# A change to a kernel

A Trainium2 kernel in raw Bass. Each change is traced through the code before it is run; then its result is given, and at the end why.

## The inputs

From the reference program:

~~~python
kernel_name = 'mk_lm_tower_d2_tok_ids256_r4_a35104'
~~~

The reference program's inputs, by name, type and shape:

~~~text
x: int32 [16, 512]
itok_BS_0_255: int32 [16, 512]
itok_BS_0_511: int32 [16, 512]
itok_BS_0_127: int32 [16, 512]
itok_BS_0_63: int32 [16, 512]
itok_BS_0_3: int32 [16, 512]
L0_tok_E_et: float32 [64, 16]
L0_tok_E_fc: float32 [64, 16]
L0_tok_E_sc: float32 [128, 16]
L0_tok_E_of: float32 [128, 16]
L0_tok_E_tt: float32 [64, 16]
L0_tok_E_rc: float32 [4, 16]
L0_tok_W: float32 [64, 96]
L0_tok_b: float32 [64]
L0_tok_gamma: float32 [64]
L0_tok_beta: float32 [64]
L0_attn_fwd_log_real: float32 [64]
L0_attn_fwd_imag: float32 [64]
L0_attn_fwd_log_Delta: float32 [64]
L0_attn_fwd_B_real: float32 [64, 64]
L0_attn_fwd_B_imag: float32 [64, 64]
L0_attn_fwd_C_real: float32 [64, 64]
L0_attn_fwd_C_imag: float32 [64, 64]
L0_attn_fwd_D: float32 [64]
L0_attn_bwd_log_real: float32 [64]
L0_attn_bwd_imag: float32 [64]
L0_attn_bwd_log_Delta: float32 [64]
L0_attn_bwd_B_real: float32 [64, 64]
L0_attn_bwd_B_imag: float32 [64, 64]
L0_attn_bwd_C_real: float32 [64, 64]
L0_attn_bwd_C_imag: float32 [64, 64]
L0_attn_bwd_D: float32 [64]
L0_ffn_Wq_pk: float32 [64, 512]
L0_ffn_pk_keys: float32 [2, 64, 8, 32]
L0_ffn_Wq: float32 [64, 512]
L0_ffn_keys_table: float32 [32768, 64]
L0_ffn_values_table: float32 [32768, 64]
L0_ffn_Wo: float32 [512, 64]
L1_attn_qkv_w: float32 [64, 192]
L1_attn_qkv_b: float32 [192]
L1_attn_proj_w: float32 [64, 64]
L1_attn_proj_b: float32 [64]
L1_ffn_router_w: float32 [8, 64]
L1_ffn_w1: float32 [8, 64, 64]
L1_ffn_b1: float32 [8, 64]
L1_ffn_w2: float32 [8, 64, 64]
L1_ffn_b2: float32 [8, 64]
~~~

## The kernel

This version passes the check below. Parts that the changes do not touch are left out, as marked.

~~~python
from contextlib import ExitStack
import concourse.bass as bass
from concourse import mybir
F32 = mybir.dt.float32
F16 = mybir.dt.float16
BF16 = mybir.dt.bfloat16
I32 = mybir.dt.int32
ALU = mybir.AluOpType
ACT = mybir.ActivationFunctionType
AX = mybir.AxisListType
P = 128
B, S, D = 16, 512, 64
TT = S // P
# ... lines 14 to 18 left out
EMB = 96
# ... lines 20 to 29 left out
EXPERTS = 8
class Chain:
# ... lines 32 to 38 left out
    def link(self, ins):
        self.add(ins)
        self.wait()
def hold(eng, sem):
    eng.sem_inc(sem, 1)
def bcast(ap, shape):
    return ap.broadcast_to(shape)
def program(nc, io, out, phases=9):
    with ExitStack() as ctx:
        def sb(name, shape, dt=F32, scope=ctx):
            return scope.enter_context(nc.sbuf_tensor(name, shape, dt))
        bank = [ctx.enter_context(nc.psum_tensor(f"bank{i}", [P, 512], F32)) for i in range(8)]
        k = {
            "sb": sb, "bank": bank,
            "h": sb("h", [P, NT, D]),
            "cen": sb("cen", [P, NT, D]),
            "rstd": sb("rstd", [P, NT]),
            "ident": sb("ident", [P, P]),
        }
        with ExitStack() as ssm:
            k["ssm"] = {
                "inw": sb("ssm_inw", [D, 2, 2, P], scope=ssm),
                "outw": sb("ssm_outw", [P, 2, 2, D], scope=ssm),
                "skip": sb("ssm_skip", [D, 2, D], scope=ssm),
# ... lines 63 to 83 left out
def prepare(nc, io, k):
    bank, ssm = k["bank"], k["ssm"]
    with ExitStack() as c:
        def sb(name, shape, dt=F32):
            return c.enter_context(nc.sbuf_tensor(name, shape, dt))
        def sem(name):
            return c.enter_context(nc.semaphore(name))
# ... lines 91 to 93 left out
        ones = sb("ones", [EMB, EMB])
# ... lines 95 to 131 left out
        def _(pe):
            pe.wait_ge(loaded, NLOAD)
            pe.wait_ge(act_need, 3)
            nc.tensor.matmul(bank[0][0:EMB, 0:1], ones[:], colsum[:, 0:1], start=True, stop=True).then_inc(pe_done, 1)
# ... lines 136 to 147 left out
        def _(e):
# ... lines 149 to 151 left out
            def tt(o, a, b, op):
                ch.link(V.tensor_tensor(o, a, b, op))
            def ts(o, a, s1, s2, op0, op1=None):
                ch.link(V.tensor_scalar(o, a, s1, s2, op0, op1) if op1 is not None else V.tensor_scalar(o, a, s1, s2, op0))
# ... lines 156 to 171 left out
            V.memset(ones[:], 1.0).then_inc(act_need, 1)
# ... lines 173 to 177 left out
            ch.link(V.reciprocal(colsum[:, 3:4], colsum[:, 2:3]))
# ... lines 179 to 183 left out
            tt(tern[:], tern[:], wt[0:EMB, :], ALU.subtract)
# ... lines 185 to 187 left out
            ch.link(V.tensor_copy(k["rowtab"][:], bank[1][:, 0:4 * D].rearrange("p (c d) -> p c d", c=4)))
# ... lines 189 to 203 left out
            ch.link(V.reciprocal(v(DEN), v(DEN)))
# ... lines 205 to 210 left out
            tt(v(CR), v(T0), v(T1), ALU.subtract)
# ... lines 212 to 216 left out
            for d in range(2):
                ts(g[:, d, 0, :], bx[:, d, 1, :], q[:, SCI, d:d + 1], -1.0, ALU.mult, ALU.mult)
                ch.link(V.scalar_tensor_tensor(g[:, d, 0, :], bx[:, d, 0, :], q[:, CR, d:d + 1], g[:, d, 0, :],
                                               ALU.mult, ALU.add))
                ts(g[:, d, 1, :], bx[:, d, 1, :], q[:, SCR, d:d + 1], None, ALU.mult)
                ch.link(V.scalar_tensor_tensor(g[:, d, 1, :], bx[:, d, 0, :], q[:, CI, d:d + 1], g[:, d, 1, :],
# ... lines 223 to 225 left out
                ts(ssm["skip"][:, d, :], k["ident"][0:D, 0:D], dx[:, d:d + 1], None, ALU.mult)
            V.memset(ssm["cos"][:, :, 0:1], 1.0).then_inc(act_need, 1)
            e.wait_ge(act_need, 5)
            ch.link(V.memset(ssm["sin"][:, :, 0:1], 0.0))
            ch.link(V.memset(ssm["decay"][:], 1.0))
# ... lines 231 to 233 left out
            while n < S:
                for d in range(2):
# ... lines 236 to 239 left out
                    ch.link(V.tensor_scalar(tmp[:, 1, 0:n], old_c, sn, None, ALU.mult))
                    ch.add(V.scalar_tensor_tensor(new_c, old_c, cs, tmp[:, 0, 0:n], ALU.mult, ALU.subtract))
                    ch.link(V.scalar_tensor_tensor(new_s, old_s, cs, tmp[:, 1, 0:n], ALU.mult, ALU.add))
                n *= 2
                if n < S:
# ... lines 245 to 247 left out
                    tt(v(CS), v(T0), v(T1), ALU.subtract)
# ... lines 249 to 251 left out
            ch.link(V.tensor_copy(ssm["inw"][:], bank[2][0:D, :].rearrange("p (d j s) -> p d j s", d=2, j=2)))
def embed(nc, io, k):
    bank, h = k["bank"], k["h"]
    with ExitStack() as c:
        def sb(name, shape, dt=F32):
            return c.enter_context(nc.sbuf_tensor(name, shape, dt))
        def sem(name):
            return c.enter_context(nc.semaphore(name))
# ... lines 260 to 268 left out
        def _(sp):
            sp.dma_start(rowid[:], io["rowid"]).then_inc(row_ready, 16)
            def load(b, j):
                for chn, parts in VOCAB.items():
                    for which, first, n in parts:
                        sp.dma_start(ids[first:first + n, j, chn, :],
                                     bcast(io[names[which]][bass.ds(b, 1), :], [n, S])).then_inc(ids_ready[j], 16)
# ... lines 276 to 282 left out
        def _(e):
            e.wait_ge(row_ready, 16)
            e.sem_inc(z_used, 2)
# ... lines 286 to 306 left out
        def _(act):
            with act.Fori(0, B // 2) as i:
                for j in range(2):
                    act.wait_ge(z_ready, 2 * i + j + 1)
                    nc.scalar.activation(h[:, bass.ds((2 * i + j) * TT, TT), :],
                                         bank[j][:, 0:TT * D].rearrange("p (t d) -> p t d", t=TT),
                                         ACT.Copy).then_inc(z_used, 1)
def statistics(nc, k, tag, affine=None):
    h, cen, rstd = k["h"], k["cen"], k["rstd"]
    Q = 4
    N = NT // Q
    with ExitStack() as c:
        def sb(name, shape, dt=F32):
            return c.enter_context(nc.sbuf_tensor(f"{tag}_{name}", shape, dt))
        def sem(name):
            return c.enter_context(nc.semaphore(f"{tag}_{name}"))
# ... lines 323 to 325 left out
        dve, centred, squared, var, std, loaded = (sem(x) for x in ("dve", "cen", "sq", "var", "std", "ld"))
# ... lines 327 to 332 left out
        def _(act):
            for i in range(Q):
                s = slice(i * N, (i + 1) * N)
                act.wait_ge(centred, i + 1)
                nc.scalar.activation(sq[:, s, :], cen[:, s, :], ACT.Square).then_inc(squared, 1)
            for i in range(Q):
                s = slice(i * N, (i + 1) * N)
# ... lines 340 to 342 left out
        def _(e):
            V = nc.vector
            ch = Chain(e, dve)
            for i in range(Q):
                s = slice(i * N, (i + 1) * N)
                ch.link(V.tensor_reduce(st[:, 0, s], h[:, s, :], AX.X, ALU.add))
                ch.link(V.tensor_scalar(st[:, 0, s], st[:, 0, s], 1.0 / D, None, ALU.mult))
                V.tensor_tensor(cen[:, s, :], h[:, s, :], bcast(st[:, 0, s].unsqueeze(2), [P, N, D]),
                                ALU.subtract).then_inc(centred, 1)
            for i in range(Q):
                s = slice(i * N, (i + 1) * N)
                e.wait_ge(squared, i + 1)
                ch.link(V.tensor_reduce(st[:, 0, s], sq[:, s, :], AX.X, ALU.add))
                V.tensor_scalar(st[:, 0, s], st[:, 0, s], 1.0 / D, EPS, ALU.mult, ALU.add).then_inc(var, 1)
            for i in range(Q):
                s = slice(i * N, (i + 1) * N)
                e.wait_ge(std, i + 1)
                ch.link(V.reciprocal(rstd[:, s], st[:, 1, s]))
                if affine is not None:
# ... lines 362 to 364 left out
                    ch.link(V.tensor_tensor(h[:, s, :], cen[:, s, :], bcast(rstd[:, s].unsqueeze(2), [P, N, D]), ALU.mult))
                    ch.link(V.tensor_tensor(h[:, s, :], h[:, s, :], bcast(gb[:, 0:1, :], [P, N, D]), ALU.mult))
                    ch.link(V.tensor_tensor(h[:, s, :], h[:, s, :], bcast(gb[:, 1:2, :], [P, N, D]), ALU.add))
# ... lines 368 to 370 left out
def ssm_layer(nc, io, k):
    bank, h, cen, rstd, ssm = k["bank"], k["h"], k["cen"], k["rstd"], k["ssm"]
    with ExitStack() as c:
        def sb(name, shape, dt=F32):
            return c.enter_context(nc.sbuf_tensor(f"s_{name}", shape, dt))
        def sem(name):
            return c.enter_context(nc.semaphore(f"s_{name}"))
        stage = sb("stage", [P, 2, TT, D])
# ... lines 379 to 384 left out
        staged, turned_t, xs_ready, u_ready, u_used, parts, sums, scanned, backed, y_ready, y_used, added = (
            sem(x) for x in ("staged", "tr", "xs", "u", "uused", "parts", "sums", "scan", "back", "y", "yused", "added"))
        held = sem("held")
# ... lines 388 to 391 left out
        def _(pe):
            def transposes(g, j):
                pe.wait_ge(staged, g + 1)
                hold(pe, held)
                for t in range(TT):
                    last = nc.tensor.transpose(bank[0][0:D, t * P:(t + 1) * P], stage[:, j, t, :], k["ident"][:])
# ... lines 398 to 405 left out
            def outputs(g, j):
                pe.wait_ge(y_used, g + 1)
                pe.wait_ge(backed, 4 * g + 4)
                for d in range(2):
                    for t in range(TT):
                        o = bank[5 + j][:, (d * TT + t) * D:(d * TT + t + 1) * D]
                        s = slice(t * P, (t + 1) * P)
                        nc.tensor.matmul(o, back[:, j, d, 0, s], ssm["outw"][:, d, 0, :], start=True, stop=False)
                        nc.tensor.matmul(o, back[:, j, d, 1, s], ssm["outw"][:, d, 1, :], start=False, stop=False)
                        last = nc.tensor.matmul(o, xs[:, j, s], ssm["skip"][:, d, :], start=False, stop=True)
# ... lines 416 to 427 left out
        def _(act):
# ... lines 429 to 431 left out
            act.sem_inc(y_used, 2)
            copy(0, 0)
            copy(1, 1)
            with act.Fori(0, B // 2) as i:
                for j in range(2):
# ... lines 437 to 439 left out
                    nc.scalar.activation(act_out[:, bass.ds(g, 1), :, :],
# ... lines 441 to 443 left out
        def _(pool):
            pool.sem_inc(sums, 1)
# ... lines 446 to 456 left out
            s = slice(0, B // 4)
            pool.wait_ge(y_used, B + 2)
            hs = h[:, 0:NT // 4, :].rearrange("p (b t) d -> p b (t d)", b=B // 4)
            for d in range(2):
                pool.wait_ge(added, d)
                nc.gpsimd.tensor_tensor(hs, hs, act_out[:, s, d, :], ALU.add).then_inc(added, 1)
        @block.vector
        def _(e):
            V = nc.vector
            def to_stage(g, j):
                e.wait_ge(turned_t, g - 1)
                at = bass.ds(g % B * TT, TT) if not isinstance(g, int) else slice(g * TT, (g + 1) * TT)
                V.tensor_tensor(stage[:, j], cen[:, at, :], bcast(rstd[:, at].unsqueeze(2), [P, TT, D]),
                                ALU.mult).then_inc(staged, 1)
            e.sem_inc(u_used, 4)
            for g in range(2):
                V.tensor_tensor(stage[:, g], cen[:, g * TT:(g + 1) * TT, :],
                                bcast(rstd[:, g * TT:(g + 1) * TT].unsqueeze(2), [P, TT, D]), ALU.mult).then_inc(staged, 1)
            with e.Fori(0, B // 2) as i:
                for j in range(2):
# ... lines 477 to 485 left out
                    to_stage(g + 2, j)
# ... lines 487 to 498 left out
def product_key_layer(nc, io, k):
    with ExitStack() as c:
        def sb(name, shape, dt=F32):
            return c.enter_context(nc.sbuf_tensor(f"k_{name}", shape, dt))
# ... lines 503 to 511 left out
def merge_keys(nc, io, k, t):
    bank = k["bank"]
    with ExitStack() as c:
        def sb(name, shape, dt=F32):
            return c.enter_context(nc.sbuf_tensor(f"m_{name}", shape, dt))
        def sem(name):
            return c.enter_context(nc.semaphore(f"m_{name}"))
# ... lines 519 to 539 left out
def turn_tokens(nc, k, tag, xt):
    bank, cen, rstd = k["bank"], k["cen"], k["rstd"]
    with ExitStack() as c:
        def sem(name):
            return c.enter_context(nc.semaphore(f"{tag}_{name}"))
        stage = c.enter_context(nc.sbuf_tensor(f"{tag}_stage", [P, 2, TT, D], F32))
        staged, turned, copied, held = sem("staged"), sem("turned"), sem("copied"), sem("held")
        block = c.enter_context(nc.Block())
        @block.vector
        def _(e):
            e.sem_inc(turned, 2)
            with e.Fori(0, B // 2) as i:
                for j in range(2):
                    g = 2 * i + j
                    at = bass.ds(g * TT, TT)
                    e.wait_ge(turned, g + 1)
                    nc.vector.tensor_tensor(stage[:, j], cen[:, at, :], bcast(rstd[:, at].unsqueeze(2), [P, TT, D]),
                                            ALU.mult).then_inc(staged, 1)
        @block.tensor
        def _(pe):
            with pe.Fori(0, B // 2) as i:
                for j in range(2):
                    g = 2 * i + j
                    pe.wait_ge(copied, g + 1)
                    pe.wait_ge(staged, g + 1)
                    hold(pe, held)
                    for x in range(TT):
                        last = nc.tensor.transpose(bank[j][0:D, x * P:(x + 1) * P], stage[:, j, x, :], k["ident"][:])
                    last.then_inc(turned, 1)
        @block.scalar
        def _(act):
            act.sem_inc(copied, 2)
            with act.Fori(0, B // 2) as i:
                for j in range(2):
                    g = 2 * i + j
                    act.wait_ge(turned, g + 3)
                    nc.scalar.activation(xt[0:D, bass.ds(g * S, S)], bank[j][0:D, :], ACT.Copy).then_inc(copied, 1)
def candidates():
    runs, at, a = [], 0, 0
# ... lines 579 to 585 left out
def memory_turns(nc, io, k, t):
# ... lines 587 to 598 left out
    with ExitStack() as c:
        def sb(name, shape, dt=F32):
            return c.enter_context(nc.sbuf_tensor(f"k_{name}", shape, dt))
        def sem(name):
            return c.enter_context(nc.semaphore(f"k_{name}"))
# ... lines 604 to 638 left out
        S_ = {x: sem(x) for x in (
            "ready", "table0", "table1", "consts", "masks", "zeroed", "staged", "scores", "sscopy", "ranked", "cands", "offsets",
            "zsummed", "abready", "abturned", "hi", "lo", "pieces", "zready", "exp", "weight", "product", "kvcopy",
            "qready", "qcopy", "zrow", "zrcopy", "zbcast", "kready", "vproj", "vready", "sim", "peaked", "prob",
            "probt", "ptcopy", "attout", "added", "dve", "held", "peheld")}
# ... lines 644 to 646 left out
        def _(sp):
# ... lines 648 to 650 left out
            def load(head, j):
                cols = bass.ds(head * JT * P, JT * P)
# ... lines 653 to 666 left out
        def _(pool):
            G = nc.gpsimd
            for x in (zi, kvs, qs):
                G.memset(x[:], 0.0).then_inc(s["zeroed"], 1)
            def stage(n, j):
                if isinstance(n, int):
                    at, hd = slice(0, S), slice(0, 1)
                else:
                    at, hd = bass.ds(n % B * S, S), bass.ds(n // B % H, 1)
                G.tensor_copy(xs[:, j, :], t["xt"][:, at]).then_inc(s["staged"], 1)
                G.tensor_copy(wqs[:, j:j + 1, :], t["wq"][:, hd, :]).then_inc(s["staged"], 1)
            def combine(n):
                pool.wait_ge(s["ranked"], 2 * TT * (n + 1))
                G.tensor_tensor(under[:], best[:], bcast(best[:, :, :, 0:1], [P, 2, TT, TOPK]), ALU.subtract).then_inc(s["cands"], 1)
                pool.wait_ge(s["cands"], CANDS * n + 1)
                for a, m, cnt, at in RUNS:
                    o = cand[:, :, at:at + m * cnt].rearrange("p t (m c) -> p t m c", m=m)
                    G.tensor_tensor(o, bcast(under[:, 0, :, a:a + m].unsqueeze(3), [P, TT, m, cnt]),
                                    bcast(under[:, 1, :, 0:cnt].unsqueeze(2), [P, TT, m, cnt]), ALU.add).then_inc(s["cands"], 1)
            stage(0, 0)
            combine(0)
            def body(n, j, tb, b, hd, i):
                pool.wait_ge(s["qready"], n + 1)
                stage(n + 1, 1 - j)
# ... lines 691 to 693 left out
        def _(pe):
            T = nc.tensor
            def scores(n, j):
                pe.wait_ge(s["staged"], 2 * n + 2)
                pe.wait_ge(s["pieces"], 2 * n)
                hd = 0 if isinstance(n, int) else bass.ds(n // B % H, 1)
                rhs = t["keyw"][:, 0:1, :] if isinstance(n, int) else t["keyw"][:, hd, :]
                for x in range(TT):
                    last = T.matmul(SC[:, x * P:(x + 1) * P], xs[:, j, x * P:(x + 1) * P], rhs, start=True, stop=True)
                last.then_inc(s["scores"], 1)
            def turn_pieces(n, r):
# ... lines 705 to 708 left out
                hold(pe, s["peheld"])
                for bb in range(2):
                    for x in range(TT):
                        at = bb * S + x * P
                        last = T.transpose(SC16[:, at:at + P], halves[:, x, 2 * r + bb:2 * r + bb + 2].rearrange("p b q k -> p (b q k)"), ident16[:])
                last.then_inc(s["abturned"], 1)
            def pair_scores(n, jp, j):
# ... lines 716 to 719 left out
                T.matmul(Z[jp % 4][:], sel[:, jp // (JT // 4) % 2, jp % (JT // 4), :], pieces[:, j, jp // (JT // 4), :],
                         start=True, stop=True).then_inc(s["zready"], 1)
            def product(n, jp, tb, i):
# ... lines 723 to 726 left out
                last = T.matmul(KV[:], table[:, tb, jp, :], wt[:, jp % 4, :], start=(jp == 0), stop=(jp == JT - 1))
# ... lines 728 to 730 left out
            def query(n, j):
                pe.wait_ge(s["prob"], 4 * n + 4)
                hold(pe, s["peheld"])
                T.matmul(X[0:D, :], wqs[:, j, :], xs[:, j, :], start=True, stop=True).then_inc(s["qready"], 1)
            def zinv_row(n, j):
                pe.wait_ge(s["added"], 4 * n + 1)
                hold(pe, s["peheld"])
                T.transpose(Y[0:TT, 0:P], zi[:, 1 - j, :], ident[:]).then_inc(s["zrow"], 1)
            def zinv_spread(n):
                pe.wait_ge(s["zrcopy"], n + 1)
                hold(pe, s["peheld"])
                for x in range(TT):
                    last = T.matmul(Y[0:D, x * P:(x + 1) * P], selz[:, x, :], zr[:], start=True, stop=True)
                last.then_inc(s["zbcast"], 1)
            def value_project(n):
                pe.wait_ge(s["kready"], n + 1)
                hold(pe, s["peheld"])
                hd = (n + (H * B - 1)) // B % H
                for x in range(TT):
                    last = T.matmul(Y[:, x * D:(x + 1) * D], kvs[0:D, x * P:(x + 1) * P], t["wo"][:, bass.ds(hd, 1), :],
                                    start=True, stop=True)
                last.then_inc(s["vproj"], 1)
            def value_project_last():
                pe.wait_ge(s["kready"], N + 1)
                for x in range(TT):
                    last = T.matmul(Y[:, x * D:(x + 1) * D], kvs[0:D, x * P:(x + 1) * P], t["wo"][:, H - 1, :],
                                    start=True, stop=True)
                last.then_inc(s["vproj"], 1)
            def sim(n, it):
# ... lines 760 to 764 left out
                if it:
                    T.matmul(X[:, 0:w - P], qs[:, it * P:w], ks[:, 0:w - P], start=True, stop=True)
                T.matmul(X[:, w - P:w], qs[:, it * P:w], ks[:, w - P:w], start=True, stop=False)
                T.matmul(X[:, w - P:w], identb[:], cmask[:], start=False, stop=True).then_inc(s["sim"], 1)
            def prob_turn(n, it):
                if it == 0:
                    pe.wait_ge(s["vready"], n + 1)
                else:
                    pe.wait_ge(s["added"], 4 * n + it + 1)
                pe.wait_ge(s["prob"], 4 * n + it + 1)
                for x in range(it + 1):
                    last = T.transpose(Y[:, x * P:(x + 1) * P], pr[:, it % 2, x * P:(x + 1) * P], ident[:])
                last.then_inc(s["probt"], 1)
            def att_out(n, it):
                pe.wait_ge(s["ptcopy"], 4 * n + it + 1)
                for x in range(it + 1):
                    last = T.matmul(Y[:, 0:D], pt[:, x * P:(x + 1) * P], vp[:, x, :], start=(x == 0), stop=(x == it))
                last.then_inc(s["attout"], 1)
            for x in ("qready", "probt", "attout"):
                pe.sem_inc(s[x], 1)
# ... lines 785 to 828 left out
        def _(act):
# ... lines 830 to 864 left out
            for x in ("kvcopy", "qcopy"):
                act.sem_inc(s[x], 1)
# ... lines 867 to 911 left out
        def _(e):
            V = nc.vector
            ch = Chain(e, s["dve"])
            def rank(n, x):
                if x == 0:
                    e.wait_ge(s["sscopy"], n + 1)
                    e.wait_ge(s["cands"], CANDS * n)
                    hold(e, s["held"])
# ... lines 920 to 922 left out
                hold(e, s["held"])
# ... lines 924 to 926 left out
                hold(e, s["held"])
                for a in range(2):
                    V.max(best[:, a, x, 8:16], rest[:, x, a, :]).then_inc(s["ranked"], 1)
            def select(n, xs_):
                if xs_[0] == 0:
                    e.wait_ge(s["cands"], CANDS * (n + 1))
                    e.wait_ge(s["zsummed"], 4 * n)
                    hold(e, s["held"])
# ... lines 935 to 937 left out
                hold(e, s["held"])
# ... lines 939 to 941 left out
                hold(e, s["held"])
# ... lines 943 to 945 left out
            def offsets(n):
                ch.link(V.tensor_scalar(sm[:, 0, :], final[:, :, TOPK - 1], -(1.0 + 2.0 ** -20), 2.0 ** -16, ALU.mult, ALU.add))
                V.tensor_scalar(sm[:, 1, :], sm[:, 0, :], CAP, -SHIFT, ALU.min, ALU.add).then_inc(s["offsets"], 1)
            def parts(n):
                e.wait_ge(s["hi"], n)
                k2 = NK // 2
                for a, out, src in ((0, ab[:, :, 0:3:2, :], ss[:, :, 0, :]), (0, ab[:, :, 4:5, :], ss[:, :, 0, 0:k2]),
                                    (1, ab[:, :, 1:4:2, :], ss[:, :, 1, :])):
                    m = out.shape[2]
                    ch.add(V.tensor_tensor(out, src.rearrange("p t (b k) -> p t b k", b=m),
                                           bcast(best[:, a, :, 0:1].unsqueeze(3), [P, TT, m, k2]), ALU.subtract))
                ch.wait()
                e.wait_ge(s["offsets"], n + 1)
                ch.link(V.tensor_tensor(ab[:, :, 1:4:2, :], ab[:, :, 1:4:2, :],
                                        bcast(sm[:, 1, :].unsqueeze(2).unsqueeze(3), [P, TT, 2, k2]), ALU.add))
# ... lines 961 to 964 left out
            def low(n):
                e.wait_ge(s["hi"], n + 1)
                v = halves[:].rearrange("p t b q k -> p (t b) q k")
                V.tensor_tensor(v[:, :, 1, :], ab[:].rearrange("p t b k -> p (t b) k"), v[:, :, 0, :],
                                ALU.subtract).then_inc(s["lo"], 1)
# ... lines 970 to 979 left out
            def scale_values(n, j):
                e.wait_ge(s["vproj"], n + 1)
                V.tensor_tensor(vp[:], Y[:, 0:TT * D].rearrange("p (t d) -> p t d", t=TT),
                                bcast(zi[:, 1 - j, :].unsqueeze(2), [P, TT, D]), ALU.mult).then_inc(s["vready"], 1)
# ... lines 984 to 987 left out
            def att_add(n, it):
# ... lines 989 to 992 left out
                if isinstance(n, int):
                    at = h[:, (B - 1) * TT + it, :]
                    V.scalar_tensor_tensor(at, Y[:, 0:D], rinv[:, it:it + 1], at, ALU.mult, ALU.add).then_inc(s["added"], 1)
                else:
                    at = h[:, bass.ds((n + (B - 1)) % B * TT + it, 1), :]
                    V.scalar_tensor_tensor(at, Y[:, 0:D].unsqueeze(1), rinv[:, it:it + 1], at, ALU.mult,
                                           ALU.add).then_inc(s["added"], 1)
            e.sem_inc(s["weight"], 4)
            e.sem_inc(s["product"], 4)
            e.sem_inc(s["added"], 1)
            e.sem_inc(s["ready"], 1)
# ... lines 1004 to 1059 left out
def window_attention(nc, io, k):
    bank, h, cen, rstd, ident = k["bank"], k["h"], k["cen"], k["rstd"], k["ident"]
    XT, QK, VAL, S0, S1, PT, OUT, TAIL = bank
    NW = S // W
    with ExitStack() as c:
        def sb(name, shape, dt=F32):
            return c.enter_context(nc.sbuf_tensor(f"w_{name}", shape, dt))
        def sem(name):
            return c.enter_context(nc.semaphore(f"w_{name}"))
# ... lines 1069 to 1073 left out
        stage = sb("stage", [P, TT, D])
# ... lines 1075 to 1086 left out
        loaded, ones, staged, turned, xs_ready, qk_ready, q_ready, k_ready, kblk_ready, v_ready, vblk_ready, scored, \
            lowered, exped, pturned, pt_ready, o_ready, o_scaled, oturned, ot_ready, projected, added, dve, held = (
                sem(x) for x in ("loaded", "ones", "staged", "turned", "xs", "qk", "q", "k", "kblk", "v", "vblk", "scored",
                                 "lowered", "exped", "pturned", "pt", "o", "oscaled", "oturned", "ot", "proj", "added",
                                 "dve", "held"))
# ... lines 1092 to 1097 left out
        def _(pe):
            T = nc.tensor
            def turn_in(g):
                pe.wait_ge(staged, g + 1)
                pe.wait_ge(xs_ready, g)
                hold(pe, held)
                for x in range(TT):
                    last = T.transpose(XT[0:D, x * P:(x + 1) * P], stage[:, x, :], ident[:])
                last.then_inc(turned, 1)
            def queries_keys(g):
                pe.wait_ge(xs_ready, g + 1)
                pe.wait_ge(k_ready, g)
                hold(pe, held)
                T.matmul(QK[:], wqk[:], xs[:, :, 0, :], start=True, stop=True).then_inc(qk_ready, 1)
            def values(g):
                pe.wait_ge(vblk_ready, g)
                hold(pe, held)
                for w in range(NW):
                    last = T.matmul(VAL[:, w * D:(w + 1) * D], xs[:, w].rearrange("p a t -> p (a t)"), wv[:],
                                    start=True, stop=True)
                last.then_inc(v_ready, 1)
            def scores(g, x):
# ... lines 1120 to 1124 left out
                hold(pe, held)
                for w2 in range(2):
                    w = 2 * x + w2
                    last = T.matmul((S0, S1)[x % 2][w2 * W:(w2 + 1) * W, :], q[:, w * W:(w + 1) * W],
                                    kblk[:, w].rearrange("p h t -> p (h t)"), start=True, stop=True)
                last.then_inc(scored, 1)
            def turn_probs(g, x):
                pe.wait_ge(exped, 4 * g + x + 3)
                pe.wait_ge(pt_ready, 4 * g + x + 1)
                for pair in range(H // 2):
                    s = slice(pair * P, (pair + 1) * P)
                    last = T.transpose(PT[:, s], ex[:, x % 2, s], ident[:])
                last.then_inc(pturned, 1)
            def weigh(g, j, x):
# ... lines 1139 to 1142 left out
                hold(pe, held)
                n = 2 * (HD + 1)
                for pair in range(H // 2):
                    for w2 in range(2):
                        at = x * 4 * n + pair * n
                        last = T.matmul(OUT[w2 * W:(w2 + 1) * W, at:at + n], pt[:, pair * P + w2 * W:pair * P + (w2 + 1) * W],
# ... lines 1149 to 1152 left out
            def turn_out(g):
                pe.wait_ge(o_scaled, g + 2)
                pe.wait_ge(added, g + 1)
                hold(pe, held)
                for x in range(TT):
                    last = T.transpose(TAIL[0:D, x * P:(x + 1) * P], o[:, x, :], ident[:])
                last.then_inc(oturned, 1)
            def project(g):
                pe.wait_ge(ot_ready, g + 1)
                hold(pe, held)
                for x in range(TT):
                    last = T.matmul(TAIL[:, x * D:(x + 1) * D], ot[:, x * P:(x + 1) * P], wp[:], start=True, stop=True)
                last.then_inc(projected, 1)
            pe.wait_ge(loaded, 80)
            pe.wait_ge(ones, 2)
            turn_in(0)
# ... lines 1169 to 1172 left out
            with pe.Fori(0, B // 2) as i:
                for j in range(2):
# ... lines 1175 to 1177 left out
                    turn_in(g + 1)
# ... lines 1179 to 1193 left out
        def _(act):
            A = nc.scalar
            def copy_in(g):
                act.wait_ge(turned, g + 1)
                A.activation(xs[0:D], bcast(XT[0:D, :].rearrange("p (w t) -> p w t", w=NW).unsqueeze(2), [D, NW, 2, W]),
# ... lines 1199 to 1209 left out
            act.sem_inc(pt_ready, 1)
# ... lines 1211 to 1228 left out
        def _(pool):
            G = nc.gpsimd
            def key_blocks(g):
                pool.wait_ge(k_ready, g + 1)
                half = NW // 2
                for s in (slice(0, half), slice(half, NW)):
                    G.tensor_tensor(kblk[:, s], bcast(kk[:].rearrange("p (w t) -> p w t", w=NW)[:, s].unsqueeze(2), [D, half, H, W]),
                                    bcast(hmask[:].unsqueeze(1).unsqueeze(3), [D, half, H, W]), ALU.mult).then_inc(kblk_ready, 1)
            G.memset(xs[D:D + 1], 1.0).then_inc(ones, 1)
            G.memset(ot[D:D + 1, :], 1.0).then_inc(ones, 1)
# ... lines 1239 to 1244 left out
        def _(e):
            V = nc.vector
            ch = Chain(e, dve)
            def to_stage(g):
                at = slice(g * TT, (g + 1) * TT) if isinstance(g, int) else bass.ds(g % B * TT, TT)
                e.wait_ge(turned, g)
                V.tensor_tensor(stage[:], cen[:, at, :], bcast(rstd[:, at].unsqueeze(2), [P, TT, D]), ALU.mult).then_inc(staged, 1)
            def lower(g, x):
                s = (S0, S1)[x % 2][:].rearrange("p (h t) -> p h t", h=H)
                e.wait_ge(scored, 4 * g + x + 1)
                ch.link(V.tensor_reduce(mx[:, x % 2, :], s, AX.X, ALU.max))
                e.wait_ge(exped, 4 * g + x + 1)
                V.tensor_tensor(low[:, x % 2], s, bcast(mx[:, x % 2, :].unsqueeze(2), [P, H, W]), ALU.subtract).then_inc(lowered, 1)
            def value_blocks(g, j):
                e.wait_ge(v_ready, g + 1)
                V.tensor_tensor(vblk[:, j, :, :, 0:HD], VAL[:].rearrange("p (n a d) -> p n a d", a=2, d=HD),
                                bcast(vmask[:].unsqueeze(1).unsqueeze(3), [P, NW * H // 2, 2, HD]), ALU.mult).then_inc(vblk_ready, 1)
            def scale(g):
                out = OUT[:, 0:TT * H * (HD + 1)].rearrange("p (x h d) -> p x h d", x=TT, h=H)
                e.wait_ge(o_ready, g + 1)
                ch.link(V.reciprocal(rs[:], out[:, :, :, HD]))
                V.tensor_tensor(o[:].rearrange("p x (h d) -> p x h d", h=H), out[:, :, :, 0:HD],
                                bcast(rs[:].unsqueeze(3), [P, TT, H, HD]), ALU.mult).then_inc(o_scaled, 1)
            def add(g):
                at = bass.ds(g * TT, TT)
                e.wait_ge(projected, g + 1)
                V.tensor_tensor(h[:, at, :], h[:, at, :], TAIL[:, 0:TT * D].rearrange("p (x d) -> p x d", x=TT),
                                ALU.add).then_inc(added, 1)
            e.sem_inc(lowered, 2)
            e.sem_inc(exped, 2)
            e.sem_inc(o_scaled, 1)
            e.sem_inc(added, 1)
            to_stage(0)
            e.wait_ge(loaded, 80)
            for j in range(2):
                ch.add(V.tensor_copy(vblk[:, j, :, :, HD], bcast(vmask[:].unsqueeze(1), [P, NW * H // 2, 2])))
            ch.wait()
            to_stage(1)
            value_blocks(0, 0)
            lower(0, 0)
            lower(0, 1)
            start = ch.n
            per_group = 5
            with e.Fori(0, B // 2) as i:
                for j in range(2):
                    g = 2 * i + j
                    ch.base, ch.n = g * per_group + start, 0
                    lower(g, 2)
                    lower(g, 3)
                    value_blocks(g + 1, 1 - j)
                    scale(g)
                    lower(g + 1, 0)
                    lower(g + 1, 1)
                    add(g)
                    to_stage(g + 2)
                    assert ch.n == per_group
def experts(nc, io, k):
    bank, h, cen, rstd, ident = k["bank"], k["h"], k["cen"], k["rstd"], k["ident"]
    XT, LG = bank[0:2]
    HID, OUT = bank[2:4], bank[4:6]
    E, PAIRS = EXPERTS, EXPERTS // 2
    with ExitStack() as c:
        def sb(name, shape, dt=F32):
            return c.enter_context(nc.sbuf_tensor(f"e_{name}", shape, dt))
        def sem(name):
            return c.enter_context(nc.semaphore(f"e_{name}"))
        router = sb("router", [D, E])
        w1 = sb("w1", [D + 1, E * D])
        w2 = sb("w2", [P, PAIRS, 2, D])
# ... lines 1314 to 1320 stand in the diff
        mx = sb("mx", [P, TT])
        low = sb("low", [P, TT, E])
        ex = sb("ex", [P, TT, E])
        zs = sb("zs", [P, 2, TT])
        prob = sb("prob", [P, TT, E])
        top = sb("top", [P, TT, 8])
        rest = sb("rest", [P, TT, E])
        den = sb("den", [P, 2, TT])
        comb = sb("comb", [P, 2, TT, E])
# ... lines 1330 to 1338 stand in the diff
            for dst, src in ((router, "router_t"), (w1, "w1"), (w2in, "w2"), (pmask, "half_rows"), (b2, "b2")):
                sp.dma_start(dst[:], io[src]).then_inc(loaded, 16)
        @block.tensor
        def _(pe):
            T = nc.tensor
            def turn_in(g):
                pe.wait_ge(staged, g + 1)
                pe.wait_ge(xs_ready, g)
                hold(pe, held)
                for x in range(TT):
                    last = T.transpose(XT[0:D, x * P:(x + 1) * P], stage[:, x, :], ident[:])
                last.then_inc(turned, 1)
            def route(g):
                pe.wait_ge(xs_ready, g + 1)
                pe.wait_ge(lowered, g)
                hold(pe, held)
                for x in range(TT):
                    last = T.matmul(LG[:, x * E:(x + 1) * E], xs[0:D, x * P:(x + 1) * P], router[:], start=True, stop=True)
                last.then_inc(routed, 1)
            def hidden(g, p):
                pe.wait_ge(gelued, PAIRS * g + p + 1)
                hold(pe, held)
                T.matmul(HID[p % 2][:], w1[:, p * P:(p + 1) * P], xs[:], start=True, stop=True).then_inc(hid_ready, 1)
            def output(g, j, x):
                if x == 0:
                    pe.wait_ge(gelued, PAIRS * (g + 1) + 2)
                pe.wait_ge(out_used, TT * g + x + 1)
# ... lines 1366 to 1433 stand in the diff
            ch = Chain(e, dve)
# ... lines 1435 to 1442 stand in the diff
                e.wait_ge(routed, g + 1)
                ch.link(V.tensor_reduce(mx[:], s, AX.X, ALU.max))
                V.tensor_tensor(low[:], s, bcast(mx[:].unsqueeze(2), [P, TT, E]), ALU.subtract).then_inc(lowered, 1)
            def choose(g, j):
                e.wait_ge(exped, g + 1)
                ch.link(V.tensor_reduce(zs[:, 0], ex[:], AX.X, ALU.add))
                ch.link(V.reciprocal(zs[:, 1], zs[:, 0]))
                ch.link(V.tensor_tensor(prob[:], ex[:], bcast(zs[:, 1].unsqueeze(2), [P, TT, E]), ALU.mult))
                hold(e, vheld)
                for x in range(TT):
                    ch.add(V.max(top[:, x, :], prob[:, x, :]))
                ch.wait()
                ch.add(V.tensor_tensor(den[:, 0], top[:, :, 0], top[:, :, 1], ALU.add))
                ch.link(V.memset(top[:, :, 2:8], -1.0))
                ch.link(V.tensor_scalar(den[:, 0], den[:, 0], 1e-12, None, ALU.max))
                hold(e, vheld)
                for x in range(TT):
                    ch.add(V.match_replace(rest[:, x, :], top[:, x, :], prob[:, x, :], 0.0))
                ch.add(V.reciprocal(den[:, 1], den[:, 0]))
                ch.wait()
                ch.link(V.tensor_tensor(rest[:], prob[:], rest[:], ALU.subtract))
                ch.link(V.tensor_tensor(comb[:, j], rest[:], bcast(den[:, 1].unsqueeze(2), [P, TT, E]), ALU.mult))
            def weigh(g, j, x):
                e.wait_ge(out_ready, TT * g + x + 1)
                e.wait_ge(summed, TT * g + x + 1)
                V.tensor_tensor(weighed[:, x % 2], OUT[x % 2][:].rearrange("p (e d) -> p e d", e=E),
                                bcast(comb[:, j, x, :].unsqueeze(2), [P, E, D]), ALU.mult).then_inc(out_used, 1)
            def add_up(g, j, x):
# ... lines 1471 to 1485 stand in the diff
                for j in range(2):
# ... lines 1487 to 1503 stand in the diff
        @block.sync
        def _(sp):
            sp.dma_start(out.rearrange("(t p) d -> p t d", p=P), k["h"][:]).then_inc(stored, 16)
            sp.wait_ge(stored, 16)
def _layout(a):
    import numpy as np
    f = {n: np.ascontiguousarray(x) for n, x in a.items()}
    io = {}
    for i, n in enumerate(["x", "itok_BS_0_255", "itok_BS_0_511", "itok_BS_0_127", "itok_BS_0_63", "itok_BS_0_3"]):
        io[f"id{i}"] = f[n]
    rowid = np.full((P, 4), -1.0, np.float32)
    tables = np.zeros((EMB + 1, 4 * P), np.float32)
    names = ["E_et", "E_fc", "E_sc", "E_of", "E_tt", "E_rc"]
    for chn, parts in VOCAB.items():
        for which, first, n in parts:
            rowid[first:first + n, chn] = np.arange(n)
            tables[16 * which:16 * which + 16, chn * P + first:chn * P + first + n] = f["L0_tok_" + names[which]].T
    tables[EMB, P:2 * P] = 1.0
    io["rowid"], io["tables_t"] = rowid, tables
    io["ident"] = np.eye(P, dtype=np.float32)
    io["w_t"] = f["L0_tok_W"].T
    io["w_bias"] = f["L0_tok_b"][None]
    io["gamma_beta"] = np.broadcast_to(np.stack([f["L0_tok_gamma"], f["L0_tok_beta"]])[None], (P, 2, D))
    ssm = [{n: f[f"L0_attn_{d}_{n}"] for n in ("log_real", "imag", "log_Delta", "B_real", "B_imag", "C_real", "C_imag", "D")}
           for d in ("fwd", "bwd")]
    prm = np.stack([np.stack([s["log_real"], s["imag"], s["log_Delta"]], -1) for s in ssm], 1)
    io["ssm_prm"] = np.concatenate([prm, prm], 0)
    io["ssm_b"] = np.stack([np.stack([np.concatenate([s["B_real"], s["B_imag"]]), np.concatenate([s["B_imag"], s["B_real"]])], 1)
                            for s in ssm], 1)
    io["ssm_c"] = np.stack([np.stack([np.concatenate([s["C_real"].T, s["C_imag"].T]), np.concatenate([s["C_imag"].T, s["C_real"].T])], 1)
                            for s in ssm], 1)
    io["ssm_d"] = np.stack([s["D"] for s in ssm], 1)
    io["wq_pk_t"] = f["L0_ffn_Wq_pk"].reshape(D, 2 * H, DK).transpose(2, 1, 0)
    io["pk_keys_t"] = f["L0_ffn_pk_keys"].transpose(3, 0, 2, 1).reshape(DK, 2 * H, NK)
    io["wq"] = f["L0_ffn_Wq"].reshape(D, H, D)
    io["wo"] = f["L0_ffn_Wo"].reshape(H, D, D).transpose(1, 0, 2)
    rows = np.concatenate([f["L0_ffn_values_table"], f["L0_ffn_keys_table"]], 1)
    rows = rows.reshape(H, 2, JT // 4, 4, 2, NK // 2, P)
    rows = np.stack([rows[:, second, :, :, first] for first, second in ((0, 0), (1, 0), (1, 1), (0, 1))])
# ... lines 1543 to 1557 left out
    io["router_t"] = f["L1_ffn_router_w"].T
    io["w1"] = np.concatenate([f["L1_ffn_w1"].transpose(1, 0, 2).reshape(D, -1), f["L1_ffn_b1"].reshape(1, -1)])
    io["w2"] = f["L1_ffn_w2"].reshape(EXPERTS // 2, P, D).transpose(1, 0, 2)
    io["b2"] = f["L1_ffn_b2"].reshape(1, -1)
# ... lines 1562 to 1575 left out
~~~

## The check

Each version is built for the chip and then run in the instruction-level simulator with its race detector on. The run must end, and the outputs must be finite and agree with the reference within bounds. A version can fail by a data race, a semaphore race, a deadlock, NaN or inf, wrong values, a read of memory that it has not written, or a refusal by the build. The simulator fills memory that was never written with NaN and refuses most reads of bytes that still belong to an earlier tile. The race detector takes semaphore waits and drains, with what follows from them, as order. Queue order serves between TensorE's matmuls and transposes, except in the row-tile case below; on another engine it does not order a compute instruction's write after an earlier compute instruction's read, whatever the distance. It also counts as data races, when nothing orders them, two engines on one PSUM bank and 32-partition quadrant, reads included; two matmuls from different row tiles of one tiling mode into one bank and quadrant; and two Pool instructions in which different Q7 cores both read or both write the same 16 partitions, the cores being counted from each operand's start partition. A wait on an engine's compute instruction covers its earlier compute instructions. Most reads of SBUF or PSUM bytes last written under another tensor's name are refused, padding included.

## Change 1, to the kernel above

~~~diff
--- before.py
+++ after.py
@@ -1314,7 +1314,11 @@
         w2in = sb("w2in", [P, PAIRS, D])
         pmask = sb("pmask", [P, 2])
         b2 = sb("b2", [1, E * D])
-        one = sb("one", [1, P])
+        b2part = sb("b2part", [1, 2, E * D])
+        b2low = sb("b2low", [1, 2, E * D], BF16)
+        b2rows = sb("b2rows", [D + 1, E * D], BF16)
+        one = sb("one", [D + 1, P], BF16)
+        skip = sb("skip", [P, 2, TT, D])
         stage = sb("stage", [P, TT, D])
         xs = sb("xs", [D + 1, S])
         hid = sb("hid", [P, 2, PAIRS, S])
@@ -1330,9 +1334,9 @@
         weighed = sb("weighed", [P, 2, E, D])
         total = sb("total", [P, 2, TT, D])
         loaded, ones, w2_ready, staged, turned, xs_ready, routed, lowered, exped, hid_ready, gelued, out_ready, out_used, \
-            summed, skipped, added, dve, held, vheld, pheld = (
+            summed, added, dve, held, vheld, pheld, skips, b2_ready = (
                 sem(x) for x in ("loaded", "ones", "w2", "staged", "turned", "xs", "routed", "lowered", "exped", "hid",
-                                 "gelued", "out", "outused", "summed", "skipped", "added", "dve", "held", "vheld", "pheld"))
+                                 "gelued", "out", "outused", "summed", "added", "dve", "held", "vheld", "pheld", "skips", "b2"))
         block = c.enter_context(nc.Block())
         @block.sync
         def _(sp):
@@ -1366,68 +1370,75 @@
                 hold(pe, held)
                 for p in range(PAIRS):
                     s = slice(p * P, (p + 1) * P)
-                    T.matmul(OUT[x % 2][:, s], one[:], b2[:, s], start=True, stop=False)
+                    T.matmul(OUT[x % 2][:, s], one[:], b2rows[:, s], start=True, stop=False)
                     last = T.matmul(OUT[x % 2][:, s], hid[:, j, p, x * P:(x + 1) * P],
                                     w2[:, p].rearrange("p a d -> p (a d)"), start=False, stop=True)
                 last.then_inc(out_ready, 1)
             pe.wait_ge(loaded, 80)
             pe.wait_ge(ones, 2)
             pe.wait_ge(w2_ready, 1)
+            pe.wait_ge(b2_ready, 2)
             turn_in(0)
             route(0)
             for p in range(PAIRS):
                 hidden(0, p)
+            turn_in(1)
+            route(1)
             with pe.Fori(0, B // 2) as i:
                 for j in range(2):
                     g = 2 * i + j
-                    turn_in(g + 1)
                     output(g, j, 0)
-                    route(g + 1)
+                    hidden(g + 1, 0)
                     output(g, j, 1)
-                    hidden(g + 1, 0)
                     hidden(g + 1, 1)
+                    hidden(g + 1, 2)
                     output(g, j, 2)
-                    hidden(g + 1, 2)
+                    hidden(g + 1, 3)
+                    turn_in(g + 2)
                     output(g, j, 3)
-                    hidden(g + 1, 3)
+                    route(g + 2)
         @block.scalar
         def _(act):
             A = nc.scalar
-            def front(g, j):
+            def front(g):
                 act.wait_ge(turned, g + 1)
                 A.activation(xs[0:D, :], XT[0:D, :], ACT.Copy).then_inc(xs_ready, 1)
                 act.wait_ge(lowered, g + 1)
                 A.activation(ex[:], low[:], ACT.Exp).then_inc(exped, 1)
+            def gelu(g, j):
                 for p in range(PAIRS):
                     act.wait_ge(hid_ready, PAIRS * g + p + 1)
                     A.activation(hid[:, j, p, :], HID[p % 2][:], ACT.Gelu).then_inc(gelued, 1)
             act.sem_inc(gelued, 2)
-            front(0, 0)
+            front(0)
+            gelu(0, 0)
+            front(1)
             with act.Fori(0, B // 2) as i:
                 for j in range(2):
-                    front(2 * i + j + 1, 1 - j)
+                    gelu(2 * i + j + 1, 1 - j)
+                    front(2 * i + j + 2)
         @block.gpsimd
         def _(pool):
             G = nc.gpsimd
-            def skip(g):
-                at = slice(g * TT, (g + 1) * TT) if isinstance(g, int) else bass.ds(g * TT, TT)
-                pool.wait_ge(staged, g + 1)
-                pool.wait_ge(added, g + 2)
-                hold(pool, pheld)
-                G.tensor_tensor(h[:, at, :], h[:, at, :], stage[:], ALU.add).then_inc(skipped, 1)
             G.memset(xs[D:D + 1, :], 1.0).then_inc(ones, 1)
+            pool.wait_ge(ones, 1)
             G.memset(one[:], 1.0).then_inc(ones, 1)
+            pool.sem_inc(added, 2)
             pool.wait_ge(ones, 2)
             with pool.Fori(0, B // 2) as i:
                 for j in range(2):
                     g = 2 * i + j
-                    skip(g)
+                    at = bass.ds(g * TT, TT)
+                    pool.wait_ge(added, g + 2)
+                    hold(pool, pheld)
+                    G.tensor_tensor(skip[:, j], cen[:, at, :], bcast(rstd[:, at].unsqueeze(2), [P, TT, D]), ALU.mult).then_inc(skips, 1)
+                    pool.wait_ge(skips, 2 * g + 1)
+                    hold(pool, pheld)
+                    G.tensor_tensor(h[:, at, :], h[:, at, :], skip[:, j], ALU.add).then_inc(skips, 1)
                     pool.wait_ge(summed, TT * (g + 1) + 2)
-                    pool.wait_ge(skipped, g + 1)
+                    pool.wait_ge(skips, 2 * g + 2)
                     hold(pool, pheld)
-                    at = bass.ds(g * TT, TT)
                     G.tensor_tensor(h[:, at, :], h[:, at, :], total[:, j], ALU.add).then_inc(added, 1)
-            pool.sem_inc(skipped, 1)
         @block.vector
         def _(e):
             V = nc.vector
@@ -1435,8 +1446,6 @@
             def to_stage(g):
                 at = slice(g * TT, (g + 1) * TT) if isinstance(g, int) else bass.ds(g % B * TT, TT)
                 e.wait_ge(turned, g)
-                if not isinstance(g, int) or g:
-                    e.wait_ge(skipped, g)
                 V.tensor_tensor(stage[:], cen[:, at, :], bcast(rstd[:, at].unsqueeze(2), [P, TT, D]), ALU.mult).then_inc(staged, 1)
             def lower(g):
                 s = LG[:, 0:TT * E].rearrange("p (x e) -> p x e", x=TT)
@@ -1471,15 +1480,23 @@
                 e.wait_ge(out_used, TT * g + x + 3)
                 V.tensor_reduce(total[:, j, x, :], weighed[:, x % 2].rearrange("p e d -> p d e"), AX.X, ALU.add).then_inc(summed, 1)
             e.sem_inc(out_used, 2)
-            e.sem_inc(added, 2)
             e.sem_inc(summed, 2)
             e.wait_ge(loaded, 80)
+            V.memset(b2rows[:], 0.0).then_inc(b2_ready, 1)
+            e.wait_ge(b2_ready, 1)
             V.tensor_tensor(w2[:], bcast(w2in[:].unsqueeze(2), [P, PAIRS, 2, D]),
                             bcast(pmask[:].unsqueeze(1).unsqueeze(3), [P, PAIRS, 2, D]), ALU.mult).then_inc(w2_ready, 1)
             to_stage(0)
-            lower(0)
-            choose(0, 0)
-            to_stage(1)
+            ch.link(V.tensor_copy(b2rows[0:1, :], b2[:]))
+            ch.link(V.tensor_tensor(b2part[:, 0], b2[:], b2rows[0:1, :], ALU.subtract))
+            ch.link(V.tensor_copy(b2low[:, 0], b2part[:, 0]))
+            ch.link(V.tensor_tensor(b2part[:, 1], b2part[:, 0], b2low[:, 0], ALU.subtract))
+            ch.link(V.tensor_copy(b2rows[32:33, :], b2low[:, 0]))
+            V.tensor_copy(b2rows[64:65, :], b2part[:, 1]).then_inc(b2_ready, 1)
+            for g in range(2):
+                lower(g)
+                choose(g, g)
+                to_stage(g + 1)
             start = ch.n
             per_group = 18
             with e.Fori(0, B // 2) as i:
@@ -1487,17 +1504,17 @@
                     g = 2 * i + j
                     ch.base, ch.n = g * per_group + start, 0
                     weigh(g, j, 0)
-                    lower(g + 1)
                     weigh(g, j, 1)
                     e.wait_ge(added, g + 1)
                     add_up(g, j, 0)
-                    choose(g + 1, 1 - j)
                     add_up(g, j, 1)
                     weigh(g, j, 2)
                     weigh(g, j, 3)
                     add_up(g, j, 2)
                     add_up(g, j, 3)
-                    to_stage(g + 2)
+                    lower(g + 2)
+                    choose(g + 2, j)
+                    to_stage(g + 3)
                     assert ch.n == per_group, ch.n
 def store(nc, k, out):
     with nc.semaphore("stored") as stored, nc.Block() as block:
~~~

### Trace

1. Hunks in order.
 - `one` becomes [65,128] BF16. New tensors: `b2part` [1,2,512] F32, `b2low` [1,2,512] BF16, `b2rows` [65,512] BF16 and `skip` [128,2,4,64] F32.
 - Semaphore `skipped` goes; `skips` and `b2_ready` arrive.
 - PE: the bias matmul reads `b2rows`, waits `b2_ready` 2, and runs `turn_in`/`route` two groups ahead.
 - ACT: `front` is split into `front` and `gelu`.
 - Pool: rebuilds the normalised rows in `skip[:, j]`, adds them to `h`, and takes over `sem_inc(added, 2)`.
 - DVE: `to_stage` loses its `skipped` wait, the b2 split is added, the prologue covers groups 0 and 1, and `lower`/`choose` move to the loop end, before `to_stage`.

2. Names and space. The semaphore tuple has 21 targets and 21 strings. Tensor `b2` and semaphore `b2` share a name, as `w2` does across the two kinds. Growth is 4096 + 2048 + 1024 + 2048 bytes less 256, about 9 KB per partition. The large visible tensors (`h` and `cen` 16 KB each, `hid` 16 KB) stay far below 208 KiB.

3. Bias values. `b2rows` is zeroed on 65 partitions. Row 0 is bf16(b2), row 32 is bf16 of the remainder, and row 64 is bf16 of the second remainder. `one` is 1 on all 65 rows, so `T.matmul(OUT..., one[:], b2rows[:, s])` gives the three-term sum, about 24 bits. All 65 contracted rows are written. `b2low[:, 1]` is never written and never read. Both SBUF inputs of each subtract start at partition 0; the outputs at 32 and 64 are quadrant starts. Both matmul operands are BF16 and PSUM stays fp32.

4. Does `start=True` for slice p=1 damage slice p=0 in the same bank? The Trainium skill's PSUM page says the first matmul clears bits, not data, over the whole bank. Slice p=0 has already received its `start=False, stop=True` matmul, so no open sum is lost.

5. b2 ordering. The memset raises `b2_ready` to 1 and DVE waits 1. Five links order copy, subtract, copy, subtract, copy. The last copy raises it to 2, the value PE awaits. Its input `b2part[:, 1]` was linked. The 1-wait can be met only by the memset, since the second increment comes later on the waiting engine.

6. Chain count. `lower` links 1. `choose` has 3 links, 4 max, then 3, then 4 match_replace and 1 reciprocal, then 2: 17. The total is 18 = `per_group`. The prologue gives `start` = 5 + 36 = 41, and bases 41, 59, ... follow.

7. Can the prologue stall? PE passes its loads and turns group 0 (`staged` 1). ACT copies it, `xs_ready` 1. PE `route(0)` gives `routed` 1, and DVE `lower(0)` gives `lowered` 1. ACT exp gives `exped` 1, `choose(0,0)` runs, and `to_stage(1)` needs `turned` 1. PE `hidden(0,0..3)` needs `gelued` 1..4, of which 2 are preset and the rest come from `gelu(0,0)`. `turn_in(1)` needs `staged` 2 and `xs_ready` 1. `front(1)` follows `gelu(0,0)`, `route(1)` needs `xs_ready` 2 and `lowered` 1, and `to_stage(2)` needs `turned` 2. All are met.

8. Loop at g=0. `output(0,0)` needs `gelued` 6 = 2+4. `hidden(1,0)` needs 5 and `hidden(1,1)` 6. `hidden(1,2)` needs 7, from `gelu(1,1)`. `output(0,2)` needs `out_used` 3, from `weigh(0)`. `turn_in(2)` needs `staged` 3 (prologue) and `xs_ready` 2. `output(0,3)` needs `out_used` 4. `route(2)` needs `xs_ready` 3, whose copy follows `gelu(1)`, and `lowered` 2. DVE `lower(2)` needs `routed` 3, and ACT then needs `lowered` 3. `to_stage(3)` needs `turned` 3. No cycle.
 At g=7, `turn_in(9)` needs `staged` 10, which `to_stage(9)` gave in trip 6. At g=15, `turn_in(17)` needs 18, from trip 14; `to_stage(18)` wraps through `g % B`. All closes.

9. Is single-buffered `xs` overwritten early? `front(g+2)` follows the wait `hid_ready` 4(g+1)+4, so all `hidden(g+1,*)` matmuls and the earlier `route(g+1)` are done. `hidden(g+1,0)` reads the right group because `route(g+1)` had waited `xs_ready` g+2.

10. `hid[:, 1-j]` is rewritten by `gelu(g+1)` after `hidden(g+1,0)`, which is behind `output(g-1,*,3)` on PE; matmuls complete in program order. HID banks: wait 4g+p+1 means gelu p-2 is done. XT: `xs_ready` g+2 before `turn_in(g+2)` proves the copy of g+1. LG: `lowered` g+2 proves both reads of g+1. No bank is shared by two engines at once.

11. `ex`, `low`, `mx`, `comb`. Exp g+2 waits `lowered` g+3, after `choose(g+1)` was linked. `lower(g+2)` rewrites `low` after `choose(g+1)` waited `exped` g+2, and that chain also covers `mx`. `choose(g+2, j)` rewrites `comb[:, j]` after `weigh(g,j,3)`: a same-engine write after read needing a wait. `add_up(g,j,3)` waits `out_used` 4g+6 = 2+4g+4, which closes it.

12. `weighed` and `total`. `weigh(x)` waits `summed` 4g+x+1, i.e. add_up x-2; `weigh(g,0)` gets `add_up(g-1,2)`. `add_up(g,j,0)` follows `added` g+1 = 2 + (g-1), so Pool's add of g-2 is done with `total[:, j]`.

13. Removed Pool waits. `staged`, and DVE's wait on `skipped`, protected `stage`, which Pool no longer reads. PE's reads are covered by `turned` g. But `staged` also ordered Pool behind DVE's statistics. Does anything still order `cen`, `rstd` and `h`? They are written in earlier Blocks. `store` issues its DMA of `h` in a fresh Block with no wait, and Pool's `stage(0, 0)` reads `t["xt"]`, written by ACT in another Block, without one. This passing code can be race-free only if Block ends order the engines. Inside this Block nobody writes `cen` or `rstd`.

14. Pool body. Trip 0: `added` 2, multiply, `skips` 1, wait 1, add, `skips` 2, wait `summed` 6 and `skips` 2, add, `added` 3. Trip 1 waits `added` 3, then 3 and 4. Trip 15 waits `added` 17, `skips` 31, 32 and `summed` 66 = 2+64. Each in-place update of `h` waits for the previous one. `skip[:, j]` reuse is behind `added`. All operands start at partition 0. The two memsets can put different cores on partition 64, and the new `pool.wait_ge(ones, 1)` orders them.

15. Increments of `added`: the preset of 2 precedes Pool's first wait, and later increments follow that wait. DVE's wait of 1 at g=0 can be met only by the preset.

16. Weighing. No fault is found. The riskiest new access is Pool's read of `cen`/`rstd` without the `staged` wait, closed by the Block boundary that `store`'s unwaited DMA of `h` also needs. Next is the `comb[:, j]` rewrite, closed by `e.wait_ge(out_used, TT * g + x + 3)`. The forecast is a pass; the remaining doubt lies in builder checks on the BF16 operands.

Verdict before the run: it passes the check (chance of passing: 88 in 100).

### Result

The version passed the check.

## Why change 1 passed

A near version failed with a data race:

~~~text
RaceCondition: Serialization hazard (Pool instruction with Q7 core 0 writing SBUF partitions 64-79 then Pool instruction with Q7 core 4 writing SBUF partitions 64-79): the earlier instruction is Pool instruction #1424 and engine Pool is only synchronized with Pool instructions through #1423 when the current instruction issues; two Q7 cores both reading, or both writing, the same 16 SBUF partitions at the same time can corrupt data and hang the Pool engine (seen on trn2 hardware). Make the Pool engine wait for the earlier instruction's completion before it issues the current one.
Earlier instruction:
[cut]
~~~

From that version to this one:

~~~diff
--- before.py
+++ after.py
@@ -1422,4 +1422,5 @@
             G = nc.gpsimd
             G.memset(xs[D:D + 1, :], 1.0).then_inc(ones, 1)
+            pool.wait_ge(ones, 1)
             G.memset(one[:], 1.0).then_inc(ones, 1)
             pool.sem_inc(added, 2)
~~~

The easiest break is between two neighbouring Pool memsets.

`G.memset(xs[D:D + 1, :], 1.0)` starts at partition 64. Cores are counted from the operand's start, so core 0 writes the block 64-79. The change widens `one` from `[1, P]` to `[D + 1, P]`, which is partitions 0 to 64, so in `G.memset(one[:], 1.0)` core 4 writes that same block. The tensors differ and no byte is shared; the clash is between two cores on the same 16 partitions.

The added `pool.wait_ge(ones, 1)` stands between them. Only the first memset can have raised `ones` by then, so the second issues after the first has completed.

The near version lacks exactly that line. Its message names core 0 and then core 4, both writing partitions 64-79, with Pool synchronised only through the instruction before the earlier one. That matches this pair.

The rule comes from the check's text and the message. The Trainium skill's GPSIMD page adds that consecutive Pool instructions are no barrier between cores. In the earlier kernel no wait was needed there: `one` lay on partition 0 alone, so core 0 served both memsets.

On a chip. No chip run of this version is shown, and a pass in the simulator leaves that open.

The trace in hindsight. The forecast was right. Step 14 decided it: it saw that the memsets "can put different cores on partition 64" and quoted the wait that orders them. It did not name them as cores 0 and 4. The recounts agree: 21 semaphores, 18 chain counts per group, `start` 41, `summed` 66 and `skips` 32 in the last trip. 

Step 13 rests on an inference about Block ends drawn from other passing blocks, and step 16 ranked that access as riskiest, above the memset pair that the near run shows failing. The pass settles in the simulator the `cen`/`rstd` reads without the `staged` wait, the BF16 operands that step 16 left open, and the `comb[:, j]` rewrite.

To carry over. When a Pool operand's partition count or start changes, count the Q7 cores from each operand's start for it and its Pool neighbours, even across different tensors. If different cores write the same 16 partitions, look for a wait on the earlier instruction's completion between them.
